# A change to a kernel

A Trainium2 kernel in raw Bass. Each change is traced through the code before it is run; then its result is given, and at the end why.

## The inputs

From the reference program:

~~~python
kernel_name = 'mk_gps_d1_gnn_r32_a1e355'
~~~

The reference program's inputs, by name, type and shape:

~~~text
x: float32 [3125, 256]
src: int32 [50000]
dst: int32 [50000]
edge_weight: float32 [50000]
L0_gnn_W: float32 [512, 256]
L0_gnn_b: float32 [256]
L0_mix_w_qkv: float32 [768, 256, 5]
L0_mix_bn_gamma: float32 [768]
L0_mix_bn_beta: float32 [768]
L0_mix_w_dw: float32 [768, 1, 5]
L0_mix_w_pw: float32 [768, 32, 1]
L0_mix_w_res: float32 [256, 512, 1]
L0_mix_b_res: float32 [256]
L0_ffn_Wr: float32 [256, 8]
L0_ffn_br: float32 [8]
L0_ffn_ln_g: float32 [8, 256]
L0_ffn_ln_b: float32 [8, 256]
L0_ffn_W1: float32 [8, 256, 1024]
L0_ffn_b1: float32 [8, 1024]
L0_ffn_W2: float32 [8, 1024, 256]
L0_ffn_b2: float32 [8, 256]
~~~

## The kernel

This version passes the check below. Parts that the changes do not touch are left out, as marked.

~~~python
from contextlib import ExitStack
import numpy as np
import concourse.bass as bass
from concourse import mybir
ALU = mybir.AluOpType
ACT = mybir.ActivationFunctionType
AX = mybir.AxisListType.X
F32 = mybir.dt.float32
BF16 = mybir.dt.bfloat16
F16 = mybir.dt.float16
I32 = mybir.dt.int32
I16 = mybir.dt.int16
ds = bass.ds
N, C, E = 3125, 256, 50000
T = 125
NT = N // T
EC = E // T
KC = 20
# ... lines 19 to 26 stand in the diff
assert NK * KC == EC and KG <= 128
GM = (EC * T + NT * (GE - 1)) // GE
EB = -(-GM // BG)
SB = -(-GM // EG)
EU = SB + NT - 1
EN = 2 * EU
UP = 228
RS = 8
RL = 3
BQ = 100
assert SB <= 2 * BQ and EU <= UP and UP % 12 == 0
SPARE = 2 * BQ * EG
MID = float(KG * GE // 2)
Q3 = 768
OC = Q3 // 128
NG = 16
TC = 500
NE, H = 8, 1024
TB = (2 * N + NE * 127) // 128
# ... lines 46 to 49 left out
WIDE = 6
# ... lines 51 to 53 left out
SR = 8
# ... lines 55 to 67 left out
MAXNORM = float(np.float32(1.0 - 1e-5))
REACH = float(np.arctanh(np.float64(MAXNORM)))
# ... lines 70 to 92 left out
def build(nc, io):
    with ExitStack() as ctx:
        def sb(name, shape, dt=F32):
            return ctx.enter_context(nc.sbuf_tensor(name, shape, dt))
        def sem(name):
            return ctx.enter_context(nc.semaphore(name))
        A = sb("arena_a", [128, OC * N])
        CC = sb("arena_c", [128, NT * C + 2 * N + GR * C])
        D = sb("arena_d", [128, 4 * H])
        ED = sb("arena_e", [128, 4 * H])
        X = sb("x", [128, NT, C])
# ... lines 104 to 109 left out
        def cutter(area):
            at = [0]
            def cut(n, dt=F32):
                a = area[:, at[0]:at[0] + n]
                at[0] += n
                return a if dt == F32 else a.bitcast(dt)
            return cut
        HC = A[:, :].rearrange("p (j n) -> p j n", j=OC)
# ... lines 118 to 121 left out
        HT = S.rearrange("p (k n) -> p k n", k=2)
        R = CC[:, NT * C + 2 * N:]
        ring = R.rearrange("p (g c) -> p g c", g=GR)
        W2 = CC[:, 0:NE * 8 * C].rearrange("p (e k c) -> p e k c", e=NE, k=8)
        cut = cutter(small)
# ... lines 127 to 136 left out
        b1T = cut(8 * NE).rearrange("p (j e) -> p j e", j=8)
        b1c = [cut(8) for _ in range(2)]
        ones3 = cut(64, BF16)
        (rstd, s1, nrm, sq_h, sq_s, cc_, epsc, o2, f2, tmpa, tmpb, tmpc, wgt1, wgt2, scl, hbias, rs1,
         root) = [cut(NT)[0:T, :] for _ in range(18)]
        stats = cut(NT * 6)[0:T, :].rearrange("p (t k) -> p t k", t=NT)
        mean_, var_ = [cut(NT)[0:T, :] for _ in range(2)]
        prod = A[0:T, 0:NT * EC // 2].bitcast(F16).rearrange("p (t c k) -> p t c k", t=NT, c=KC)
        cut = cutter(A[:, NT * EC // 2:])
        same = cut((KC - 1) * EC // 2, BF16)[0:T, :].rearrange("p (s n) -> p s n", s=KC - 1)
        tile_c = cut(EC // 2, BF16)[0:T, :]
        pc = cut(EC)[0:T, :]
        e_q = cut(EC // 2, BF16)[0:T, :]
        member = A[0:T, NT * EC:NT * EC + NT * EC // 2].bitcast(BF16).rearrange("p (t c k) -> p t c k", t=NT, c=KC)
        cut = cutter(A)
        hotq = [cut(NQ * KC // 2, BF16)[0:T, :].rearrange("p (a q c) -> p a q c", q=NQ, c=2) for _ in range(2)]
        hotf = [cut(NF * NQ * KC // 2, BF16)[0:T, :].rearrange("p (a n c) -> p a n c", n=NF * NQ, c=2) for _ in range(2)]
# ... lines 154 to 159 stand in the diff
        hb = [cut(C)[0:T, :] for _ in range(2)]
        ybuf = [cut(C)[0:T, :] for _ in range(2)] + [R[0:T, 2700 + C * s:2700 + C * s + C] for s in range(YB - 2)]
        cut = cutter(ED)
        field = cut(NF * EC // 2, BF16)[0:T, :].rearrange("p (f c) -> p f c", f=NF)
        iota_c = cut(128 * 4 // 2, BF16)[0:T, :].rearrange("p (n c) -> p n c", c=4)
        staged = cut(NK * GE * NF // 2)
        ebase = staged[0:T, 0:NT * NK // 2].bitcast(F16)
        stage = staged.bitcast(BF16).rearrange("p (k n) -> p k n", k=NK)
        didx = cut(NK, I32)
        keep_on = cut((NK - 1) * NT // 2 + 1, BF16)[:, 0:(NK - 1) * NT].rearrange("p (k t) -> p k t", t=NT)
        carry = [cut(GE * NF // 2, BF16)[0:NT, :] for _ in range(2)]
        gfirst_t = cut(NK)[0:NT, :]
        cut = cutter(ED[:, 3700:])
        trow, srow, nrow = [cut(n, I32) for n in (UP // 4, UP // 3, UP // 3)]
        cut = cutter(A[:, 11500:])
        iota_u, ubase, usb = [cut(UP) for _ in range(3)]
        ustep, ufrac, uneed = [cut(UP // 2, BF16)[0:NT, :] for _ in range(3)]
        usel = cut(UP, BF16).rearrange("p (q u) -> p q u", q=2)
        udiag = cut(3 * NT)[0:NT, :].rearrange("p (k t) -> p k t", k=3)
        ucol = cut(3)[0:NT, :]
        utile, uneed_f, upack = [cut(UP)[0:1, :] for _ in range(3)]
        place_hot = A[0:NT, 10000:10000 + NK * 64].bitcast(BF16).rearrange("p (k n) -> p k n", k=NK)
        cut = cutter(ED)
        recs_raw = cut(4 * 128 * NF // 2, BF16)[0:BQ, :].rearrange("p (q e f) -> p q e f", q=2, f=NF)
        wcols = cut(2 * UP)
# ... lines 185 to 190 stand in the diff
        cut = cutter(R)
        cut(2 * EC)
        gcmp = cut(NK * NT).rearrange("p (k t) -> p k t", k=NK)
        in_tile, in_chunk = [cut(NT * NK) for _ in range(2)]
        assert 2 * EC + 3 * NK * NT <= 2700
        cut = cutter(R[:, GR * C - 256:])
        ident_b, tri_b, ones_b = [cut(64, BF16) for _ in range(3)]
# ... lines 198 to 203 stand in the diff
        tot_b = cut(NT * NK // 2, BF16)[0:T, :]
        dest, over_, spare, keep = [cut(NK) for _ in range(4)]
        dumped = cut(NK)
        nblk, bcum = [cut(NT) for _ in range(2)]
        u3 = cut(3 * NT).rearrange("p (k t) -> p k t", k=3)
        ucum = cut(NT)
        cut = cutter(D)
        wq = cut(2 * Q3).rearrange("p (k c) -> p k c", k=2)
        bd = cut(OC * 128).rearrange("p (j c) -> p j c", j=OC)
        wres = cut(4 * C).rearrange("p (k c) -> p k c", k=4)
        bres = cut(C)[0:T, :]
        iota_g = D[:, 4096 - T * 4:4096].bitcast(BF16).rearrange("p (n c) -> p n c", c=8)
        cut = cutter(D)
        oT = [cut(500).rearrange("p (k n) -> p k n", k=4) for _ in range(2)]
        osq = cut(512)[0:T, :]
        cut = cutter(bn)
        dw, gamma, beta, bna, bnb, bnt = [cut(OC) for _ in range(6)]
        bst = cut(42 * OC).rearrange("p (j i k) -> p j i k", j=OC, i=7)
        bmv = cut(2 * OC).rearrange("p (j k) -> p j k", j=OC)
        cut = cutter(S)
# ... lines 224 to 228 left out
        cut = cutter(D)
        zT = [cut(2 * T).rearrange("p (k n) -> p k n", k=2) for _ in range(2)]
        cut = cutter(D)
# ... lines 232 to 237 left out
        cut = cutter(D)
        gel = [cut(H) for _ in range(2)]
        W1b = [a.rearrange("p (k h) -> p k h", k=2) for a in (D[:, 2 * H:4 * H], ED[:, 0:2 * H])]
        xsb = [ED[:, 2880 + ZW * s:2880 + ZW * s + ZW] for s in range(4)]
        cut = cutter(node)
        xeT = [cut(2 * 128).rearrange("p (k n) -> p k n", k=2) for _ in range(2)]
        ysb = [cut(C) for _ in range(2)]
        cut = cutter(ED)
# ... lines 246 to 257 left out
        cut = cutter(bn)
        fetch, home = [cut(TB, I32) for _ in range(2)]
# ... lines 260 to 264 left out
        expert_row = CC[:, NE * 8 * C:NE * 8 * C + TB].bitcast(I32)
        ps = ctx.enter_context(nc.psum_tensor("ps", [128, 8, 512], F32))
        psf = ps[:, :, :].rearrange("p b n -> p (b n)")
        def unit_sums(u):
            return ps[0:T, 6 + u % 2, 0:C]
        ld_src, ld_edges, ld_w, ld_bd = sem("ld_src"), sem("ld_edges"), sem("ld_w"), sem("ld_bd")
        ld_x = [sem(f"ld_x{u}") for u in range(5)]
        ld_g = sem("ld_g")
        zeroed, bd_zeroed = sem("zeroed"), sem("bd_zeroed")
        filled = sem("filled")
        pool_c = sem("pool_c")
        dve_step, pool_step = sem("dve_step"), sem("pool_step")
        row_in = sem("row_in")
        row_out = sem("row_out")
        act_go = sem("act_go")
        mix_added, m_gb = sem("mixing_added"), sem("m_gb")
        mixed = sem("mixed")
        ft_ready, f2_ready = sem("ft_ready"), sem("f2_ready")
        e_tile, e_mem, e_pairs, e_field = sem("edge_tiles"), sem("edge_members"), sem("edge_pairs"), sem("edge_fields")
# ... lines 284 to 289 stand in the diff
        e_dest, e_hot, e_mm, e_stage = sem("edge_dest"), sem("edge_hot"), sem("edge_sort_mm"), sem("edge_staged")
        e_scat, e_tr, e_rec = sem("edge_scattered"), sem("edge_transposed"), sem("edge_records")
        u_steps, u_mm, u_rows = sem("unit_steps"), sem("unit_mm"), sem("unit_rows")
        landed, freed = sem("superblocks_landed"), sem("superblocks_free")
        ln_ready, hb_ready = sem("ln_ready"), sem("hb_ready")
        tp_done, tp_evac = sem("tp_done"), sem("tp_evac")
        y_mm, y_ready, acc_ready, acc_init = sem("y_mm"), sem("y_ready"), sem("acc_ready"), sem("acc_init")
        y_out = [sem(f"y_stored{k}") for k in range(YB)]
        qk_mm, qk_act, qk_dve = sem("qk_mm"), sem("qk_act"), sem("qk_dve")
        bn_ready, hc_ready, bd_ready = sem("bn_ready"), sem("hc_ready"), sem("bd_ready")
        p_h, p_s, a_h, a_s, a_root = sem("mix_h"), sem("mix_s"), sem("mix_h_out"), sem("mix_s_out"), sem("mix_root")
        v_eps, a_den, v_at = sem("mix_eps"), sem("mix_den"), sem("mix_attention")
        p_tr, a_oT, a_sq, p_ft, a_out = sem("mix_tr"), sem("mix_oT"), sem("mix_sq"), sem("mix_ft"), sem("mix_out")
        recs_in = sem("recs_in")
        gix_ready = sem("gix_ready")
        gth = [sem(f"gathered{k}") for k in range(GR)]
        hot_ready, selm, g_mm, g_acc = sem("selection_hot"), sem("selection_ready"), sem("g_mm"), sem("g_acc")
        n_x, n_v, n_p = sem("node_rows"), sem("node_stats"), sem("node_rows_of_pool")
# ... lines 308 to 323 left out
        def _(sp):
# ... lines 325 to 333 left out
            sp.wait_ge(zeroed, 1 + SPARE // BQ // BG)
            sp.dma_start(io["rec_d"][0:SPARE, :].rearrange("(p j) f -> p (j f)", p=BQ), zero[0:BQ, :].bitcast(BF16)).then_inc(filled, 16)
# ... lines 336 to 354 left out
            sp.dma_start(recs_raw.rearrange("p q e f -> p q (e f)")[:, 0, :],
                         io["rec_d"][0:SPARE, :].rearrange("(q p g) n -> p q (g n)", q=2, p=BQ)[:, 0, :]).then_inc(recs_in, 16)
# ... lines 357 to 396 left out
            sp.dma_start(b2s, io["b2"].partition_broadcast(128)).then_inc(b_in, 16)
            out_t = io["out"][0:N, :].rearrange("(t p) c -> p t c", p=T)
            for u in range(5):
                t = 5 * u
                sp.dma_start(out_t[0:112, t:t + 5, :], X[0:112, t:t + 5, :]).then_inc(base_out, 16)
                sp.dma_start(out_t[112:T, t:t + 5, :], X[112:T, t:t + 5, :]).then_inc(base_out, 16)
        @block.gpsimd
        def _(pool):
            P = nc.gpsimd
            count = [0]
            def chain(ins):
                count[0] += 1
                ins.then_inc(pool_step, 1)
                pool.wait_ge(pool_step, count[0])
            P.iota(iota, [[1, 128]], base=0, channel_multiplier=0, allow_small_or_imprecise_dtypes=True).then_inc(pool_c, 1)
            P.iota(pcol, [[0, 1]], base=0, channel_multiplier=1, allow_small_or_imprecise_dtypes=True).then_inc(pool_c, 1)
            for mask, n in ((in_tile, NK), (in_chunk, NT)):
                m3 = mask.rearrange("p (a b) -> p a b", b=n)
# ... lines 415 to 424 stand in the diff
            P.iota(iota_c, [[1, 128], [0, 4]], base=0, channel_multiplier=0, allow_small_or_imprecise_dtypes=True).then_inc(pool_c, 1)
            P.iota(iota_g, [[1, T], [0, 8]], base=0, channel_multiplier=0, allow_small_or_imprecise_dtypes=True).then_inc(pool_c, 1)
            P.memset(zero, 0.0).then_inc(zeroed, 1)
            pool.wait_ge(zeroed, 1)
            empty = zero.bitcast(I16).rearrange("p (b g e f) -> p b (g e) f", g=BG, e=GE, f=NF)
            for b in range(SPARE // BQ // BG):
                P.iota(empty[:, b, :, 0], [[1, 128]], base=CODE + 512 * b, channel_multiplier=0, allow_small_or_imprecise_dtypes=True).then_inc(zeroed, 1)
            kt = "p (k t) -> p k t"
            gfirst_k, gcum_k, koff_k, delta_k = [a.rearrange(kt, k=NK) for a in (gfirst, gcum, koff, delta)]
            step_k = gcum2.rearrange("p (t k) -> p k t", t=NT)
            pool.wait_ge(e_groups, 1)
            pool.wait_ge(pool_c, 10)
            places = pcol.to_broadcast([128, NK])
            P.tensor_scalar(gcmp, gfirst_k, pcol, None, ALU.is_le)
            P.tensor_scalar(over_, gcum_k[:, :, NT - 1], pcol, None, ALU.is_le)
            chain(P.tensor_tensor(spare, spare, places, ALU.subtract))
            pool.wait_ge(e_part, 1)
            chain(P.tensor_tensor(over_[:, 0:NK - 1], over_[:, 0:NK - 1], dumped[:, 0:NK - 1], ALU.add))
            P.tensor_scalar(keep, over_, -1.0, 1.0, ALU.mult, ALU.add)
            chain(P.tensor_tensor(spare, spare, over_, ALU.mult))
            P.tensor_tensor(spare, spare, places, ALU.add)
            pool.wait_ge(e_small, 1)
            chain(P.tensor_tensor(delta_k, nblk.unsqueeze(1).to_broadcast([128, NK, NT]), step_k, ALU.subtract))
            P.tensor_copy(koff_k[:, :, 0:1], delta_k[:, :, 0:1])
            chain(P.tensor_tensor(koff_k[:, :, 1:NT], delta_k[:, :, 1:NT], delta_k[:, :, 0:NT - 1], ALU.subtract))
            chain(P.tensor_tensor(gcmp, gcmp, koff_k, ALU.mult))
            pool.sem_inc(e_offs, 1)
            P.iota(iota_u, [[1, UP]], base=0, channel_multiplier=0, allow_small_or_imprecise_dtypes=True).then_inc(pool_c, 1)
            for k in range(1, NK):
                P.tensor_scalar(place_hot[:, k, :], iota[0:NT, :], gfirst_t[:, k:k + 1], None, ALU.is_equal).then_inc(e_place, 1)
# ... lines 455 to 460 left out
            P.memset(bd, 0.0).then_inc(bd_zeroed, 1)
            for k in range(YB):
                pool.wait_ge(y_out[k], 16 * len(range(k, NT, YB)))
            pool.wait_ge(gix_ready, 1)
            for b in range(EB):
# ... lines 466 to 469 left out
                at = (2 * (b // 2 // BQ) + b % 2) * BQ + b // 2 % BQ
                pool.indirect_dma_start(ring[:, b % GR, :], None, io["y_d"],
                                        bass.IndirectOffsetOnAxis(gix[:, at:at + 1], 0)).then_inc(gth[b % GR], 16)
            pool.wait_ge(g_acc, EU)
            pool.wait_ge(mixed, 1)
            for t in range(2, NT, 3):
                chain(P.tensor_scalar(ACC[:, t, :], ACC[:, t, :], 0.0, None, ALU.max))
                P.tensor_tensor(X[0:T, t, :], ACC[:, t, :], X[0:T, t, :], ALU.add).then_inc(n_p, 1)
            lift = [T, NT, NE]
            pool.wait_ge(gate_w, 1)
            P.tensor_tensor(lg, oh1, wgt1.unsqueeze(2).to_broadcast(lift), ALU.mult)
            chain(P.tensor_tensor(cand, oh2, wgt2.unsqueeze(2).to_broadcast(lift), ALU.mult))
            P.tensor_tensor(gates[:, :, 0:NE], lg, cand, ALU.add).then_inc(g_ready, 1)
# ... lines 483 to 503 left out
        def _(pe):
            pe.wait_ge(e_mem, 1)
            for c in range(KC):
                mm = nc.tensor.matmul(ps[0:T, 0, 0:NT * NK], ident_b[0:T, 0:T], member[:, :, c, :], start=(c == 0), stop=(c == KC - 1))
            mm.then_inc(e_cnt, 1)
            pe.wait_ge(e_pairs, 1)
            for d in range(1, KC):
                lo = NK * d if d > 1 else 0
                nc.tensor.matmul(ps[0:T, 3, lo:EC], ident_b[0:T, 0:T], same[:, d - 1, lo:EC], start=(d == 1), stop=False)
# ... lines 513 to 516 left out
            def turn(t):
                pe.wait_ge(hb_ready, t + 1)
                need(pe, tp_evac, t - 1)
                for k in range(2):
                    mm = nc.tensor.transpose(ps[:, 4 - 2 * (t % 2), 128 * k:128 * k + T],
                                             hb[t % 2][:, 128 * k:128 * k + 128], ident[0:T, 0:T])
                mm.then_inc(tp_done, 1)
            def nodes(t):
# ... lines 525 to 527 left out
                for k in range(2):
                    mm = nc.tensor.matmul(ps[0:T, 5 + t % 3, :], HT[:, k, T * t:T * t + T], gnn2[:, k, :], start=(k == 0), stop=(k == 1))
                mm.then_inc(y_mm, 1)
# ... lines 531 to 537 left out
            for u in range(5):
                pe.wait_ge(e_prod, u + 1)
                for t in range(5 * u, 5 * u + 5):
                    mm = nc.tensor.matmul(ps[0:T, 3, 0:EC], ident_h[0:T, 0:T], prod[:, t, :, :].rearrange("p c k -> p (c k)"),
                                          start=False, stop=(t == NT - 1))
            mm.then_inc(e_slot, 1)
            for t in range(EARLY, AHEAD):
                tile(t)
            for k in range(NK):
                pe.wait_ge(e_hot, k + 1)
                need(pe, e_stage, k - 1)
                for c in range(KC):
                    mm = nc.tensor.matmul(ps[:, k % 2, 0:NF * NQ], hotp[k % 2][:, c // 4, :, c % 4], hotf[k % 2][:, c // 2, :, c % 2],
                                          start=(c == 0), stop=(k == 0 and c == KC - 1))
                    if k >= 1 and c == KC // 2:
# ... lines 553 to 556 left out
                        nc.tensor.matmul(ps[0:NT, 3, 0:NF * NQ], keep_on[:, k - 1, :], stage[:, k - 1, :], start=True, stop=True).then_inc(e_left, 1)
                if k >= 1:
                    pe.wait_ge(e_place, k)
                    pe.wait_ge(e_carry, k)
                    mm = nc.tensor.matmul(ps[:, k % 2, 0:NF * NQ], place_hot[:, k, :],
                                          carry[(k - 1) % 2], start=False, stop=True)
                mm.then_inc(e_mm, 1)
                for t in range(tiles_to(k), tiles_to(k + 1)):
                    tile(t)
            pe.wait_ge(u_steps, 1)
            pe.wait_ge(e_carry, NK - 1)
            pe.wait_ge(tp_evac, NT)
            nc.tensor.matmul(ps[:, 3, 0:UP], ones_b[0:NT, :], ustep, start=True, stop=True)
            nc.tensor.matmul(ps[:, 3, UP:2 * UP], ones_b[0:NT, :], ufrac, start=True, stop=True)
            nc.tensor.matmul(ps[:, 4, 0:UP], ones_b[0:NT, :], uneed, start=True, stop=True).then_inc(u_mm, 1)
            pe.wait_ge(e_stage, NK)
            pe.wait_ge(recs_in, 32)
            psb = psf[:, 0:256].bitcast(BF16)
            for q in range(2):
                for j in range(2):
                    at = 128 * (2 * q + j)
                    mm = nc.tensor.transpose(psb[:, at:at + BQ], recs_raw[:, q, 128 * j:128 * j + 128, 0], ident_b[0:BQ, 0:BQ])
            mm.then_inc(e_tr, 1)
# ... lines 580 to 589 stand in the diff
            blocks = {}
            def sum_edges(u):
                if u % 3 == 0:
                    packed = pe.value_load(srow[0:1, u // 3:u // 3 + 1], min_val=0, max_val=2 ** 24 - 1)
                    for i in range(3):
                        blocks[u + i] = pe.compute_val((packed >> 8 * i) & 255)
                s = blocks.pop(u)
                at = nc.s_assert_within(pe.compute_val((s & (RS - 1)) * 2), 0, GR - 2,
                                        skip_runtime_bounds_check_because="three bits, doubled")
                pe.wait_ge(landed, pe.compute_val(s + 1))
                pe.wait_ge(selm, 2 * u + 2)
                need(pe, g_acc, u - 1)
                for j in range(2):
                    mm = nc.tensor.matmul(unit_sums(u), sel[(2 * u + j) % SR], ring[:, ds(at + j, 1), :].rearrange("p a c -> p (a c)"),
                                          start=(j == 0), stop=(j == 1))
                mm.then_inc(g_mm, 1)
            pe.wait_ge(ld_w, 16 * 11)
            def project(n):
# ... lines 608 to 610 left out
                for k in range(2):
                    mm = nc.tensor.matmul(ps[:, j, 0:w], wq[:, k, 128 * j:128 * j + 128], HT[:, k, i * TC:i * TC + w],
                                          start=(k == 0), stop=(k == 1))
                mm.then_inc(qk_mm, 1)
# ... lines 615 to 619 left out
            def channel_rows(t):
# ... lines 621 to 623 left out
                for j in range(OC):
                    mm = nc.tensor.transpose(psf[0:T, 128 * j:128 * j + 128], HC[:, j, T * t:T * t + T], ident)
                mm.then_inc(p_h, 1)
            def channel_sums(t):
                pe.wait_ge(bd_ready, 1)
                need(pe, a_s, t)
                for j in range(OC):
                    mm = nc.tensor.matmul(psf[0:T, 1024 + 128 * j:1152 + 128 * j], HC[:, j, T * t:T * t + T], bd[:, j, :],
                                          start=True, stop=True)
                mm.then_inc(p_s, 1)
            def mix_transpose(t):
                pe.wait_ge(v_at, 5 * (t + 1))
                need(pe, a_oT, t)
                for k in range(4):
                    mm = nc.tensor.transpose(ps[:, 4, 128 * k:128 * k + T], o[t % 2][:, 128 * k:128 * k + 128], ident[0:T, 0:T])
                mm.then_inc(p_tr, 1)
            def mix_out(t):
                pe.wait_ge(a_oT, t + 1)
                need(pe, a_out, t)
                for k in range(4):
                    mm = nc.tensor.matmul(ps[0:T, 5, 0:C], oT[t % 2][:, k, :], wres[:, k, :],
                                          start=(k == 0), stop=(k == 3))
                mm.then_inc(p_ft, 1)
# ... lines 647 to 668 left out
            def logits(t):
                pe.wait_ge(z_T, t + 1)
                for k in range(2):
                    mm = nc.tensor.matmul(ps[0:T, 7, NE * t:NE * (t + WIDE)], zT[t % 2][:, k, :],
                                          Wr[:, k, :].unsqueeze(1).to_broadcast([128, WIDE, NE]), start=(k == 0), stop=(k == 1))
                mm.then_inc(z_lg, 1)
            def token_transposes(t):
# ... lines 676 to 680 left out
                for k in range(2):
                    mm = nc.tensor.transpose(ps[:, t % 2, 128 * k:128 * k + T], X[0:T, t, 128 * k:128 * k + 128], ident[0:T, 0:T])
                mm.then_inc(z_tr, 1)
# ... lines 684 to 693 left out
            for g in range(len(LA) - 1):
# ... lines 695 to 697 left out
                for i in range(4 * LA[g], min(4 * LA[g + 1], 2 * NT)):
                    a = i // 4 - LA[g]
                    mm = nc.tensor.matmul(ps[:, 2, 0:2 * TB], lists[g % 2][:, a, :, i % 4],
                                          owner[g % 2][:, a, 1:3, :, i % 4].rearrange("p f b -> p (f b)"),
                                          start=(i == 0), stop=(i == 2 * NT - 1))
                mm.then_inc(l_mm, 1)
            pe.wait_ge(w1_in, 16 * NE)
            pe.wait_ge(tok_slots, 1)
            def ex_x(b, s, r):
                need(pe, m_xn, b + 1)
                need(pe, m_xe, 2 * b)
                for k in range(2):
                    mm = nc.tensor.transpose(ps[:, 6, 128 * k:128 * k + 128], xsb[s][:, 128 * k:128 * k + 128], ident)
                mm.then_inc(m_xt, 1)
            def ex_1(b, s):
# ... lines 713 to 715 left out
                for j in range(8):
                    for k in range(2):
                        mm = nc.tensor.matmul(psf[:, 1024 * s + 128 * j:1024 * s + 128 * j + 128],
                                              W1b[s][:, k, 128 * j:128 * j + 128], xeT[s][:, k, :],
                                              start=(k == 0), stop=(k == 1))
                mm.then_inc(m_g1, 1)
            def ex_2(b, s, e):
# ... lines 723 to 725 left out
                for k in range(8):
                    mm = nc.tensor.matmul(out, gel[s][:, 128 * k:128 * k + 128], W2[:, ds(e, 1), k, :], start=(k == 0), stop=(k == 7))
                mm.then_inc(m_g2, 1)
# ... lines 729 to 742 left out
        def _(act):
            act.dma_start(src_i, io["src"].rearrange("(p c) -> p c", p=T)).then_inc(ld_src, 16)
            act.dma_start(dst_i, io["dst"].rearrange("(p c) -> p c", p=T)).then_inc(ld_edges, 16)
            act.dma_start(w_e, io["edge_weight"].rearrange("(p c) -> p c", p=T)).then_inc(ld_edges, 16)
# ... lines 747 to 775 left out
            def stage_out(k):
                act.wait_ge(e_mm, k + 1)
                nc.scalar.activation(stage[:, k, :].rearrange("p (e f) -> p f e", f=NF),
                                     ps[:, k % 2, 0:NF * NQ].rearrange("p (f q) -> p f q", f=NF), ACT.Copy).then_inc(e_stage, 1)
# ... lines 780 to 784 left out
            def carry_out(k):
                act.wait_ge(e_left, k + 1)
                nc.scalar.activation(carry[k % 2].rearrange("p (f e) -> p f e", f=NF),
                                     ps[0:NT, 3, 0:NF * NQ].rearrange("p (e f) -> p f e", f=NF), ACT.Copy).then_inc(e_carry, 1)
# ... lines 789 to 795 left out
            act.dma_start(recs_raw.rearrange("p q e f -> p q (e f)")[:, 1, :],
                          io["rec_d"][0:SPARE, :].rearrange("(q p g) n -> p q (g n)", q=2, p=BQ)[:, 1, :]).then_inc(recs_in, 16)
            act.wait_ge(gix_ready, 1)
            act.wait_ge(e_rec, 3)
            def select(b):
# ... lines 801 to 804 left out
                nc.scalar.activation(sel[b % SR], hot[b // 8 % 2][:, :, b % 8], ACT.Copy, scale=wcols[:, b:b + 1]).then_inc(selm, 1)
# ... lines 806 to 825 left out
            def rows_out(t):
                act.wait_ge(p_h, t + 1)
                need(act, v_at, 5 * (t - 1))
                h = psf[0:T, 0:Q3]
# ... lines 830 to 832 left out
            def sums_out(t):
                act.wait_ge(p_s, t + 1)
                s2 = psf[0:T, 1024:1024 + Q3]
# ... lines 836 to 912 left out
            def gelu(b, s, r):
# ... lines 914 to 916 left out
                for j in range(8):
                    ins = nc.scalar.activation(gel[s % 2][:, 128 * j:128 * j + 128],
                                               psf[:, 1024 * (s % 2) + 128 * j:1024 * (s % 2) + 128 * j + 128], ACT.Gelu,
# ... lines 920 to 931 left out
        def _(v):
            V = nc.vector
            count = [0]
            def chain(ins):
                count[0] += 1
                ins.then_inc(dve_step, 1)
                v.wait_ge(dve_step, count[0])
            V.memset(ones, 1.0)
            V.memset(ones3, 1.0)
            V.memset(ones_b, 1.0)
            v.wait_ge(pool_c, 2)
            V.tensor_scalar(tri_b, iota, pcol, None, ALU.is_gt)
            V.tensor_scalar(ident_b, iota, pcol, None, ALU.is_equal)
            V.tensor_scalar(ident_h, iota, pcol, None, ALU.is_equal)
            V.tensor_scalar(ident, iota, pcol, None, ALU.is_equal)
            v.wait_ge(ld_src, 16)
            chain(V.tensor_copy(src_f, src_i))
            chain(V.tensor_scalar(e1, src_f, 1.0 / T, down(T), ALU.mult, ALU.add))
            chain(V.tensor_scalar(tile_f, e1, ROUND, -ROUND, ALU.add, ALU.add))
            chain(V.tensor_copy(tile_c.rearrange("p (c k) -> p k c", c=KC), tile_f.rearrange("p (k c) -> p k c", k=NK)))
            for t in range(NT):
                hit = V.tensor_scalar(member[:, t, :, :].rearrange("p c k -> p (c k)"), tile_c, float(t), None, ALU.is_equal)
            hit.then_inc(e_mem, 1)
            V.memset(same[:, 0, 0:NK], 0.0)
# ... lines 956 to 964 stand in the diff
                    st = V.bn_stats(stats[:, t, :], X[0:T, t, :])
            chain(st)
            def layer_aggr():
                chain(V.tensor_tensor(tmpa, stats[:, :, 2], stats[:, :, 5], ALU.add))
                V.tensor_tensor(mean_, stats[:, :, 1], stats[:, :, 4], ALU.add)
                chain(V.tensor_tensor(tmpb, stats[:, :, 1], stats[:, :, 4], ALU.subtract))
                chain(V.scalar_tensor_tensor(tmpb, tmpb, 0.25, tmpb, ALU.mult, ALU.mult))
                chain(V.tensor_scalar(mean_, mean_, 0.5, None, ALU.mult))
                chain(V.scalar_tensor_tensor(var_, tmpa, 1.0 / C, tmpb, ALU.mult, ALU.add))
            layer_aggr()
            chain(V.tensor_scalar(tmpa, var_, LN_EPS, None, ALU.add))
            v.sem_inc(row_in, 1)
            tk = "p (t k) -> p t k"
            kt = "p (k t) -> p k t"
            v.wait_ge(e_cnt, 1)
            V.tensor_copy(tot_b, ps[0:T, 0, 0:NT * NK]).then_inc(e_totb, 1)
            v.wait_ge(row_out, 1)
            chain(V.reciprocal(rstd, nrm))
            chain(V.tensor_tensor(tmpa, var_, rstd, ALU.mult))
            V.scalar_tensor_tensor(tmpa, tmpa, float(C), rstd, ALU.mult, ALU.mult).then_inc(row_in, 1)
# ... lines 985 to 987 left out
            chain(V.tensor_tensor(delta, gcum2, ps[:, 2, 0:NT * NK], ALU.subtract))
# ... lines 989 to 1003 left out
            chain(V.tensor_tensor(sq_s, sq_s, s1, ALU.subtract))
# ... lines 1005 to 1015 left out
            chain(V.tensor_tensor(koff.rearrange("p (k t) -> p t k", k=NK), ng.rearrange(tk, t=NT), below.rearrange(tk, t=NT), ALU.subtract))
            chain(V.tensor_tensor_scan(gcum, in_chunk, koff, 0.0, ALU.mult, ALU.add))
            chain(V.tensor_tensor(gfirst, gcum, koff, ALU.subtract))
            chain(V.tensor_tensor(gcum2.rearrange(tk, t=NT), gfirst.rearrange("p (k t) -> p t k", k=NK), below.rearrange(tk, t=NT), ALU.subtract))
            chain(V.scalar_tensor_tensor(koff[0:T, :], gcum2[0:T, :], float(GE), before_[0:T, :], ALU.mult, ALU.add))
            chain(V.scalar_tensor_tensor(ebase, ps[0:T, 1, 0:NT * NK], -MID, koff[0:T, :], ALU.add, ALU.add))
            v.sem_inc(e_groups, 1)
            for u in range(5):
                V.tensor_tensor(prod[:, 5 * u:5 * u + 5, :, :], member[:, 5 * u:5 * u + 5, :, :],
                                ebase.rearrange(tk, t=NT)[:, 5 * u:5 * u + 5, :].unsqueeze(2).to_broadcast([T, 5, KC, NK]),
# ... lines 1026 to 1029 left out
            chain(V.tensor_tensor(nblk, bcum, nblk, ALU.subtract))
            v.sem_inc(e_small, 1)
            chain(V.tensor_tensor(ng_t[:, :, 0:NK - 1], ng_t[:, :, 0:NK - 1], below_t[:, :, 1:NK], ALU.subtract))
# ... lines 1033 to 1037 left out
            chain(V.tensor_tensor(own, gfirst_k[0:NT, :, :], ident[0:NT, 0:NT].unsqueeze(1).to_broadcast([NT, NK, NT]), ALU.mult))
            chain(V.tensor_reduce(gfirst_t, own, AX, ALU.add))
            v.sem_inc(e_part, 1)
            def slots(lo, hi):
                cols = slice(KC * lo, KC * hi)
                chain(V.tensor_scalar(pa.rearrange("p (k c) -> p k c", k=NK)[:, lo:hi, :],
                                      ps[0:T, 3, 0:EC].rearrange("p (c k) -> p k c", c=KC)[:, lo:hi, :], MID, None, ALU.add))
                chain(V.tensor_scalar(pb[:, cols], pa[:, cols], 1.0 / GE, down(GE), ALU.mult, ALU.add))
                chain(V.tensor_scalar(e_p[:, cols], pb[:, cols], ROUND, -ROUND, ALU.add, ALU.add))
                chain(V.scalar_tensor_tensor(e_q[:, cols], e_p[:, cols], -float(GE), pa[:, cols], ALU.mult, ALU.add))
            def unit_steps():
                first, odd, whole = [u3[:, i, :] for i in range(3)]
                chain(V.tensor_scalar(whole, bcum, 1.0 / EG, down(EG), ALU.mult, ALU.add))
                chain(V.tensor_scalar(whole, whole, ROUND, -ROUND, ALU.add, ALU.add))
                chain(V.scalar_tensor_tensor(odd, whole, float(EG), bcum, ALU.mult, ALU.is_lt))
                chain(V.tensor_tensor_scan(ucum, odd, odd, 0.0, ALU.add, ALU.max))
                chain(V.tensor_tensor(first, whole, ucum, ALU.add))
                chain(V.tensor_tensor(udiag, u3[0:NT, :, :], ident[0:NT, 0:NT].unsqueeze(1).to_broadcast([NT, 3, NT]), ALU.mult))
                chain(V.tensor_reduce(ucol, udiag, AX, ALU.add))
                v.wait_ge(pool_c, 11)
                V.tensor_scalar(ustep, iota_u[0:NT, :], ucol[:, 0:1], None, ALU.is_ge)
                V.tensor_scalar(ufrac, iota_u[0:NT, :], ucol[:, 0:1], ucol[:, 1:2], ALU.is_ge, ALU.mult)
                chain(V.tensor_scalar(uneed, iota_u[0:NT, :], ucol[:, 2:3], ucol[:, 1:2], ALU.is_ge, ALU.mult))
# ... lines 1061 to 1067 stand in the diff
                chain(V.tensor_scalar(usb, usb, SB - 1.0, None, ALU.min))
                V.tensor_scalar(usel[:, 0, :], usb, pcol, None, ALU.is_equal)
                V.tensor_scalar(usel[:, 1, :], usb, pcol2, None, ALU.is_equal)
                by3 = [a[0:1, :].rearrange("p (a d) -> p a d", d=3) for a in (usb, uneed_f)]
                for a, out in zip(by3, (srow, nrow)):
                    pk = upack[:, 0:UP // 3]
                    chain(V.scalar_tensor_tensor(pk, a[:, :, 2], 256.0, a[:, :, 1], ALU.mult, ALU.add))
                    chain(V.scalar_tensor_tensor(out[0:1, :], pk, 256.0, a[:, :, 0], ALU.mult, ALU.add))
                by4 = utile.rearrange("p (a d) -> p a d", d=4)
                pk = upack[:, 0:UP // 4]
                chain(V.scalar_tensor_tensor(pk, by4[:, :, 3], 32.0, by4[:, :, 2], ALU.mult, ALU.add))
                chain(V.scalar_tensor_tensor(pk, pk, 32.0, by4[:, :, 1], ALU.mult, ALU.add))
                chain(V.scalar_tensor_tensor(trow[0:1, :], pk, 32.0, by4[:, :, 0], ALU.mult, ALU.add))
                v.sem_inc(u_rows, 1)
            v.wait_ge(e_slot, 1)
            v.wait_ge(e_field, 3)
            v.wait_ge(pool_c, 10)
            slots(0, 2)
            for k in range(NK):
                cols = slice(KC * k, KC * k + KC)
                h = k % 2
                need(v, e_mm, k - 1)
                V.tensor_tensor(hotp[h], e_p[:, cols].rearrange("p (a c) -> p a c", c=4).unsqueeze(2).to_broadcast([T, KC // 4, 128, 4]),
                                iota_c.unsqueeze(1).to_broadcast([T, KC // 4, 128, 4]), ALU.is_equal)
                two = [T, KC // 2, NQ, 2]
                chain(V.tensor_tensor(hotq[h], e_q[:, cols].rearrange("p (a c) -> p a c", c=2).unsqueeze(2).to_broadcast(two),
                                      iota_c[:, 0:NQ, 0:2].unsqueeze(1).to_broadcast(two), ALU.is_equal))
                for f in range(NF):
                    last = V.tensor_tensor(hotf[h][:, :, NQ * f:NQ * f + NQ, :], hotq[h],
                                           field[:, f, cols].rearrange("p (a c) -> p a c", c=2).unsqueeze(2).to_broadcast(two), ALU.mult)
                last.then_inc(e_hot, 1)
                if k == 1:
                    slots(2, NK)
                    v.sem_inc(e_read, 1)
                    v.wait_ge(e_offs, 1)
                    chain(V.tensor_reduce(dest, gcmp, AX, ALU.add))
                    chain(V.tensor_tensor(dest, dest, keep, ALU.mult))
                    V.tensor_tensor(didx, dest, spare, ALU.add).then_inc(e_dest, 1)
                if k == 2:
                    unit_steps()
            unit_rows()
            v.wait_ge(ld_g, 48)
            v.wait_ge(acc_ready, NT)
            v.wait_ge(e_scat, 16 * NK)
            HB = NT // 2
            def bias(lo, hi):
                V.tensor_tensor(ACC[:, lo:hi, :], ACC[:, lo:hi, :], bg[0:T, :].unsqueeze(1).to_broadcast([T, hi - lo, C]),
                                ALU.add).then_inc(acc_init, 1)
# ... lines 1116 to 1132 stand in the diff
                if 8 * n >= EN:
                    return
                need(v, selm, min(8 * (n - 1), EN))
                V.tensor_tensor(hot[n % 2], rowb[:, 8 * n:8 * n + 8].unsqueeze(1).to_broadcast([128, T, 8]), iota_g,
                                ALU.is_equal).then_inc(hot_ready, 1)
            hots(0)
            hots(1)
            bias(HB, NT)
            v.wait_ge(acc_init, 2)
            rows = {}
            def digits(u):
                if u % 4 or u >= EU:
                    return
                packed = v.value_load(trow[0:1, u // 4:u // 4 + 1], min_val=0, max_val=32 ** 4 - 1)
                for i in range(min(4, EU - u)):
                    rows[u + i] = v.compute_val((packed >> 5 * i) & 31)
            def add_sums(u):
# ... lines 1150 to 1186 left out
            V.tensor_tensor(bnb, beta, bnb, ALU.subtract).then_inc(bn_ready, 1)
# ... lines 1188 to 1207 left out
            def products(t):
# ... lines 1209 to 1211 left out
                V.tensor_tensor(grouped(o[t % 2]), grouped(rden), ksum.unsqueeze(2).to_broadcast([T, NG, 32]), ALU.mult).then_inc(v_at, 1)
# ... lines 1213 to 1289 left out
            V.tensor_copy(iota_4, iota[0:T, :].unsqueeze(2).to_broadcast([T, 128, 4]))
# ... lines 1291 to 1295 left out
            V.tensor_copy(tile_b[:, 0:2 * NT].rearrange("p (t c) -> p t c", c=2), iota[0:T, 0:NT].unsqueeze(2).to_broadcast([T, NT, 2]))
            V.tensor_scalar(emin, iota[0:T, 0:NE], -100.0, None, ALU.add)
            V.tensor_scalar(pone, pcol, 1.0, None, ALU.add)
            chain(V.tensor_scalar(ppad, pcol, float(N + 1), None, ALU.add))
# ... lines 1300 to 1307 left out
            chain(V.tensor_tensor(part, mean_.unsqueeze(2).to_broadcast(lift),
                                  ps[0:T, 3, 0:NE].unsqueeze(1).to_broadcast(lift), ALU.mult))
            chain(V.tensor_tensor(part, part, rstd.unsqueeze(2).to_broadcast(lift), ALU.mult))
            chain(V.tensor_tensor(part, br[0:T, :].unsqueeze(1).to_broadcast(lift), part, ALU.subtract))
            v.wait_ge(z_lg, NT)
            chain(V.tensor_tensor(lg, ps[0:T, 7, 0:NT * NE].rearrange("p (t e) -> p t e", t=NT), rstd.unsqueeze(2).to_broadcast(lift), ALU.mult))
            chain(V.tensor_tensor(lg, lg, part, ALU.add))
            eidx = iota[0:T, 0:NE].unsqueeze(1).to_broadcast(lift)
            eneg = emin.unsqueeze(1).to_broadcast(lift)
            def best(values, m, idx, hot):
                chain(V.tensor_reduce(m, values, AX, ALU.max))
                chain(V.tensor_tensor(t1, values, m.unsqueeze(2).to_broadcast(lift), ALU.is_equal))
                chain(V.scalar_tensor_tensor(t1, t1, -100.0, eidx, ALU.mult, ALU.add))
                chain(V.tensor_reduce(idx, t1, AX, ALU.min))
                chain(V.tensor_tensor(hot, eneg, idx.unsqueeze(2).to_broadcast(lift), ALU.is_equal))
# ... lines 1323 to 1326 left out
            V.tensor_tensor(e21, m2, m1, ALU.subtract).then_inc(row_in, 1)
# ... lines 1328 to 1338 left out
            V.tensor_tensor(pos, cs, ps[0:T, 0, 0:200], ALU.subtract)
            chain(V.tensor_tensor(adj8, bend, bexp, ALU.subtract))
            chain(V.scalar_tensor_tensor(cand, adj8.unsqueeze(1).to_broadcast(lift), 128.0, pos.rearrange("p (e t) -> p t e", e=NE),
# ... lines 1342 to 1349 left out
            def columns(a, g):
                n = LA[g + 1] - LA[g]
                return a[:, 4 * LA[g]:4 * LA[g + 1]].rearrange("p (a c) -> p a c", c=4).unsqueeze(2), n
            def slot_lists(g):
                need(v, l_mm, g - 1)
                sp_, n = columns(slot_p, g)
                V.tensor_tensor(lists[g % 2][:, 0:n, :, :], sp_.to_broadcast([T, n, 128, 4]),
                                iota_4.unsqueeze(1).to_broadcast([T, n, 128, 4]), ALU.is_equal)
                sq_, n = columns(slot_q, g)
                V.tensor_tensor(owner[g % 2][:, 0:n, 0, :, :], sq_.to_broadcast([T, n, TB, 4]),
                                iota_4[:, 0:TB, :].unsqueeze(1).to_broadcast([T, n, TB, 4]), ALU.is_equal).then_inc(l_hot, 1)
            def slot_tiles(g):
                v.wait_ge(l_hot, g + 1)
                tb_, n = columns(tile_b, g)
                V.tensor_tensor(owner[g % 2][:, 0:n, 2, :, :], owner[g % 2][:, 0:n, 0, :, :], tb_.to_broadcast([T, n, TB, 4]),
# ... lines 1365 to 1370 left out
            def block_experts():
                chain(V.tensor_tensor(bcmp, iota[0:1, 0:TB].unsqueeze(2).to_broadcast([1, TB, NE]),
                                      bend[0:1, :].unsqueeze(1).to_broadcast([1, TB, NE]), ALU.is_ge))
# ... lines 1374 to 1385 left out
            chain(V.scalar_tensor_tensor(lcol, ps[:, 2, TB:2 * TB], float(T), ocol, ALU.mult, ALU.add))
# ... lines 1387 to 1435 left out
def kernel(x, src, dst, edge_weight, L0_gnn_W, L0_gnn_b, L0_mix_w_qkv, L0_mix_bn_gamma, L0_mix_bn_beta,
# ... lines 1437 to 1455 left out
    io["rec_d"] = nc.dram_tensor("rec_d", (SPARE + NK * 128, GE * NF), BF16, kind="Internal").ap()
# ... lines 1457 to 1459 left out
~~~

## The check

Each version is built for the chip and then run in the instruction-level simulator with its race detector on. The run must end, and the outputs must be finite and agree with the reference within bounds. A version can fail by a data race, a semaphore race, a deadlock, NaN or inf, wrong values, a read of memory that it has not written, or a refusal by the build. The simulator fills memory that was never written with NaN and refuses most reads of bytes that still belong to an earlier tile.

## Change 1, to the kernel above

~~~diff
--- before.py
+++ after.py
@@ -19,8 +19,11 @@
 NK = EC // KC
 GE = 32
 NQ = GE
-NF = 5
-CODE = 0x3000
+NF = 4
+CODE = 0x1000
+ROW = 0xFFF
+TOP = 0x3000
+LOW = 0x3FFF
 EG = 8
 BG = 128 // GE
 KG = (KC * T + 2 * NT * (GE - 1)) // GE
@@ -154,6 +157,7 @@
         cut = cutter(A[:, 15000:])
         src_i, dst_i = [cut(EC, I32)[0:T, :] for _ in range(2)]
         w_e, src_f, tile_f, e1 = [cut(EC)[0:T, :] for _ in range(4)]
+        w_bits = w_e.bitcast(I32)
         zero = S[:, 3750:3750 + SPARE // BQ * GE * NF // 2]
         cut = cutter(A[:, 15000:])
         hotp = [cut(64 * KC, BF16)[0:T, :].rearrange("p (a n c) -> p a n c", n=128, c=4) for _ in range(2)]
@@ -185,6 +189,9 @@
         gix = cut(4 * BQ, I32)
         rowb = cut(UP, BF16)
         cut = cutter(ED)
+        code = [cut(2 * UP, I32) for _ in range(2)]
+        code += [a[:, 0:2 * UP].bitcast(I32) for a in (ED[:, 2108:2656], ED[:, 2656:3656])]
+        cut = cutter(ED)
         hot = [cut(T * 4, BF16).rearrange("p (n c) -> p n c", c=8) for _ in range(2)]
         cut = cutter(ED[:, 2656:])
         sel = [cut(T) for _ in range(SR)]
@@ -198,6 +205,9 @@
         ident_h = cut(64, F16)
         cut = cutter(R)
         pa, pb = [cut(EC)[0:T, :] for _ in range(2)]
+        cut = cutter(R)
+        bits = [cut(EC, I32)[0:T, :] for _ in range(3)] + [w_bits]
+        codes = [field[:, f, :].bitcast(I16) for f in range(NF)]
         e_p = bn[0:T, 40:40 + EC // 2].bitcast(BF16)
         cut = cutter(D)
         ng, gcum, gcum2, gfirst, koff, delta = [cut(NT * NK) for _ in range(6)]
@@ -284,6 +294,7 @@
         e_part, e_read, e_place = sem("edge_partial_groups"), sem("edge_places_read"), sem("edge_first_places")
         e_left, e_carry = sem("edge_groups_left"), sem("edge_groups_carried")
         e_offs = sem("edge_offsets")
+        e_bits = sem("edge_weight_bits")
         e_cnt, e_totb, e_pre = sem("edge_counts"), sem("edge_counts_copied"), sem("edge_prefixes")
         e_groups, e_small = sem("edge_groups"), sem("edge_tile_totals")
         e_prod, e_slot = sem("edge_products"), sem("edge_slots_summed")
@@ -415,10 +426,9 @@
                 P.memset(m3[:, :, 0:1], 0.0).then_inc(pool_c, 1)
                 P.memset(m3[:, :, 1:n], 1.0).then_inc(pool_c, 1)
             pool.wait_ge(ld_edges, 32)
-            chain(P.tensor_copy(field[:, 2, :], w_e))
-            chain(P.tensor_tensor(w_e, w_e, field[:, 2, :], ALU.subtract))
-            chain(P.tensor_copy(field[:, 3, :], w_e))
-            P.tensor_tensor(field[:, 4, :], w_e, field[:, 3, :], ALU.subtract).then_inc(e_field, 1)
+            pool.wait_ge(e_bits, 1)
+            P.tensor_scalar(codes[2], bits[2], float(CODE), None, ALU.add)
+            P.tensor_scalar(codes[3], bits[3], float(CODE), None, ALU.add).then_inc(e_field, 1)
             P.iota(pcol2, [[0, 1]], base=BQ, channel_multiplier=1, allow_small_or_imprecise_dtypes=True).then_inc(pool_c, 1)
             P.iota(spare, [[128, NK]], base=SPARE, channel_multiplier=1,
                    allow_small_or_imprecise_dtypes=True).then_inc(pool_c, 1)
@@ -580,10 +590,10 @@
             pe.wait_ge(u_rows, 1)
             pe.wait_ge(y_ready, NT)
             pe.wait_ge(acc_ready, NT)
-            for f in range(1, NF):
+            for f in range(NF):
                 for j in range(2):
                     for q in range(2):
-                        mm = nc.tensor.matmul(ps[:, (1, 2, 5, 6)[f - 1], UP * j:UP * j + UP], recs_raw[:, q, 128 * j:128 * j + 128, f],
+                        mm = nc.tensor.matmul(ps[:, (1, 2, 5, 6)[f], UP * j:UP * j + UP], recs_raw[:, q, 128 * j:128 * j + 128, f],
                                               usel[0:BQ, q, :], start=(q == 0), stop=(q == 1))
             mm.then_inc(e_tr, 1)
             pe.wait_ge(e_rec, 3)
@@ -956,9 +966,6 @@
             for d in range(1, KC):
                 pair_ = V.tensor_tensor(same[:, d - 1, NK * d:EC], tile_c[:, NK * d:EC], tile_c[:, 0:EC - NK * d], ALU.is_equal)
             pair_.then_inc(e_pairs, 1)
-            V.tensor_scalar(field[:, 1, :].bitcast(I16), src_i, float(CODE), None, ALU.add).then_inc(e_field, 1)
-            v.wait_ge(ld_edges, 32)
-            V.tensor_scalar(field[:, 0, :].bitcast(I16), dst_i, float(CODE), None, ALU.add).then_inc(e_field, 1)
             for u in range(5):
                 v.wait_ge(ld_x[u], 32)
                 for t in range(5 * u, 5 * u + 5):
@@ -1061,7 +1068,7 @@
                 v.sem_inc(u_steps, 1)
             def unit_rows():
                 v.wait_ge(u_mm, 1)
-                V.tensor_scalar(ubase, ps[:, 3, 0:UP], float(T), float(CODE), ALU.mult, ALU.add)
+                V.tensor_scalar(ubase, ps[:, 3, 0:UP], float(T), None, ALU.mult)
                 V.tensor_scalar(utile, ps[0:1, 3, 0:UP], NT - 1.0, None, ALU.min)
                 V.tensor_tensor(uneed_f, iota_u[0:1, :], ps[0:1, 4, 0:UP], ALU.add)
                 chain(V.tensor_tensor(usb, iota_u, ps[:, 3, UP:2 * UP], ALU.subtract))
@@ -1116,17 +1123,26 @@
             bias(0, HB)
             v.wait_ge(e_tr, 1)
             gix4 = gix.rearrange("p (q n) -> p q n", q=4)
-            V.tensor_scalar(gix4, psf[:, 0:256].bitcast(I16).rearrange("p (q n) -> p q n", q=4)[:, :, 0:BQ], -float(CODE), 0.0,
-                            ALU.add, ALU.max).then_inc(gix_ready, 1)
+            chain(V.tensor_scalar(gix4, psf[:, 0:256].bitcast(I16).rearrange("p (q n) -> p q n", q=4)[:, :, 0:BQ], -float(CODE), 0.0,
+                                  ALU.add, ALU.max))
+            V.tensor_scalar(gix, gix, ROW, None, ALU.bitwise_and).then_inc(gix_ready, 1)
             v.wait_ge(e_tr, 2)
             by_unit = "p (u j) -> p j u"
-            w2_, row2 = wcols.rearrange(by_unit, j=2), rowb.rearrange(by_unit, j=2)
-            row_codes = ps[:, 1, 0:2 * UP].bitcast(I16).rearrange("p (j u h) -> p j u h", j=2, h=2)[:, :, :, 1]
-            parts = [ps[:, k, 0:2 * UP].rearrange("p (j u) -> p j u", j=2) for k in (2, 5, 6)]
-            V.tensor_tensor(row2, row_codes, ubase.unsqueeze(1).to_broadcast([128, 2, UP]), ALU.subtract)
-            chain(V.tensor_copy(w2_, parts[0]))
-            chain(V.tensor_tensor(w2_, w2_, parts[1], ALU.add))
-            chain(V.tensor_tensor(w2_, w2_, parts[2], ALU.add))
+            w2_, row2 = wcols.bitcast(I32).rearrange(by_unit, j=2), rowb.rearrange(by_unit, j=2)
+            both = [a.rearrange("p (j u) -> p j u", j=2) for a in code]
+            def unpack(f):
+                raw = ps[:, (1, 2, 5, 6)[f], 0:2 * UP].bitcast(I16).rearrange("p (n h) -> p n h", h=2)[:, :, 1]
+                return V.tensor_scalar(code[f], raw, -float(CODE), 0.0, ALU.add, ALU.max)
+            for f in (1, 0, 2):
+                unpack(f)
+            chain(unpack(3))
+            V.scalar_tensor_tensor(code[3], code[3], 14, code[2], ALU.logical_shift_left, ALU.bitwise_or)
+            V.tensor_scalar(code[0], code[0], 12, 28, ALU.logical_shift_right, ALU.logical_shift_left)
+            chain(V.tensor_scalar(code[2], code[1], 12, 30, ALU.logical_shift_right, ALU.logical_shift_left))
+            V.tensor_tensor(code[0], code[0], code[2], ALU.bitwise_or)
+            chain(V.tensor_scalar(code[1], code[1], ROW, None, ALU.bitwise_and))
+            V.tensor_tensor(row2, both[1], ubase.unsqueeze(1).to_broadcast([128, 2, UP]), ALU.subtract)
+            chain(V.tensor_tensor(w2_, both[3], both[0], ALU.bitwise_or))
             v.wait_ge(gix_ready, 1)
             v.sem_inc(e_rec, 3)
             def hots(n):
~~~

### Trace

1. The hunks in order.
 - Constants: NF 5 to 4, CODE 0x3000 to 0x1000; new ROW, TOP, LOW.
 - w_bits: an int32 view of w_e in arena A.
 - code[0..3]: int32 views of ED.
 - bits[0..2]: cut from R; bits[3] is w_bits. codes[f]: int16 views of field.
 - A new semaphore, e_bits.
 - Pool: four float split instructions become a wait on e_bits and two tensor_scalar adds into codes[2] and codes[3].
 - PE: the record matmuls run f = 0..3 over banks 1, 2, 5, 6.
 - Vector: both tensor_scalar writes of field[:, 1] and field[:, 0] are removed, with the ld_edges wait between them.
 - unit_rows: ubase loses CODE.
 - gix: masked with ROW. The decode of codes into row2 and w2_ is rewritten.

2. Shapes after NF = 4. SPARE = 2*100*8 = 1600. zero has 16*32*4/2 = 1024 fp32 columns, or 2048 int16. The view `(b g e f)` takes 4*32*4 = 512 per b, so b = 4, and SPARE // BQ // BG = 16 // 4 = 4. The loop bases are 0x1000 + 512*b. A matmul output of NF*NQ = 128 fp32 columns fits one bank. rec_d rows and recs_raw both use NF. These shapes agree.

3. Views of code. code[0] is ED 0:456 and code[1] is 456:912. ED[:, 2108:2656] has 548 columns and ED[:, 2656:3656] has 1000, both at least 456. ED has 4096. Nothing is out of bounds.

4. Views of bits. R starts with bits[0] at 0:400, bits[1] at 400:800 and bits[2] at 800:1200. gcmp is at 800:1300, so bits[2] shares its bytes. Pool would read bits[2] before its own later write of gcmp, and between the two it waits for `zeroed` on a later memset of its own, so the overlap is in order on that engine.
 pa and pb lie on bits[0] and bits[1]; they are written only in slots(), after `v.wait_ge(e_field, 3)`.

5. Who writes bits[0], bits[1] and bits[2]? The diff names them in the definition and in the two Pool reads `bits[2]` and `bits[3]`. No `+` line writes any of them. Under another name, pa and pb (V, in slots) and gcmp (Pool, after e_groups) are later uses. bits[3] aliases w_e, which the DMA on ACT fills. So the producer of bits[2] is missing from every changed line; whether that read is ever reached depends on the wait before it.

6. Who increments e_bits? The line `e_bits = sem("edge_weight_bits")` is added by this diff, so the previous version had no such name. An unchanged omitted line that used it would have been a NameError in a version that passes. Every use must therefore be in a `+` line. The only other one is `pool.wait_ge(e_bits, 1)`.
 Could a hunk be missing? The offsets are +3 after hunk 1, +4 at 185, +7 at 198, +10 at 284, +11 at 415, +10 at 580 and 956, +7 at 1061 and 1116. The headers read 154/157, 185/189, 198/205, 284/294, 415/426, 580/590, 956/966, 1061/1068, 1116/1123. All agree, so no hunk is hidden between them. e_bits stays at 0.

7. Pool, run by hand. It issues iota, pcol and the mask memsets, and passes `pool.wait_ge(ld_edges, 32)` when the dst and weight DMAs land. Then it needs e_bits >= 1 with the value at 0. It stops there. The codes[2] write, pcol2, spare, iota_c, iota_g, zero and everything after are never issued. So the unwritten bits[2] is not read.

8. Is e_field affected separately? Before, V incremented it twice (field 1 and field 0) and Pool once, for 3. Both V increments are removed; Pool's single one remains. `v.wait_ge(e_field, 3)` is unchanged ahead of slots(0, 2). Even with Pool moving, the printed increments would reach 1. Omitted lines cannot supply the other two: in the passing version they would have made the total 5, and the two removed writes are exactly those whose completion the 3 stood for. This is a second permanent stop.

9. Who else waits behind Pool? SP waits `zeroed` for 1 + 4 = 5, which never begins. V waits `pool_c` for 10, and PE waits e_hot for k + 1. PE passes e_hot only after V issues hotp and the hotf products, and V is stopped at e_field. All of them lead back to step 7.

10. Could another failure come earlier in time? The removed `v.wait_ge(ld_edges, 32)` stood before bn_stats on X, which has its own `v.wait_ge(ld_x[u], 32)`. V's early writes include src_f, tile_f, e1, tile_c, member, same, stats and the counts. Does any of them touch dst_i or w_e at A 15000 and on without that wait? src_i to e1 occupy 15000:17400, with dst_i and w_e at 15400:16200 and src_f, tile_f and e1 after them. prod ends at 5000. member spans 10000:15000. The cut holding same and tile_c starts at 5000 with same taking 19*200 = 3800 columns, then tile_c 200, pc 400 and e_q 200, ending at 9600. No overlap with the DMA landing area. hotp starts at 15000 too, but its writes come after the e_field wait.

11. Legality of the new instructions. The integer adds on Pool use SBUF operands only. The V bitwise and shift instructions work on int32 SBUF tiles; the Trainium skill's page on DVE scalar operands and raw-bit mode says AND, OR and logical shifts are exact on the 32-bit lane. The reads of raw codes from PSUM are int16 at 2-byte alignment, which the PSUM page allows for reads, and each takes one PSUM input. No refusal is visible. One further semaphore is small against the 256 on the core, of which some are reserved.

12. The decode is never reached. Its content: codes[0] and codes[1] would also be unwritten, since both V writes are gone. That fault sits behind the stop.

13. Ranking. The unincremented e_bits stops Pool on every schedule, and the e_field target of 3 with one increment left stops V on every schedule. The unwritten bits and codes would be read only past those waits. The forecast is a hang, met before any wrong or unwritten data is consumed.

Verdict before the run: it deadlocks (chance of passing: 2 in 100).

### Result

The version deadlocked.

~~~text
DeadlockException: Deadlock detected!
simulate(): machine quiescent with 16 timeline(s) still parked — deadlock:
  The program has branches, so an instruction said to be still to come may never run.
  Core 0: PL is stuck at I-2803 (TensorScalarPtr, ker
~~~

## Trying a fix

Steps 5 to 8 found it. `PL`, Pool in the cut message, is parked behind `e_bits`, which nothing raises. Vector must supply `bits[0]` to `bits[3]`, the `e_bits` increment, the two missing `codes` writes, and the other two `e_field` increments, where the change removed their predecessors.

~~~diff
--- before.py
+++ after.py
@@ -967,4 +967,14 @@
                 pair_ = V.tensor_tensor(same[:, d - 1, NK * d:EC], tile_c[:, NK * d:EC], tile_c[:, 0:EC - NK * d], ALU.is_equal)
             pair_.then_inc(e_pairs, 1)
+            v.wait_ge(ld_edges, 32)
+            V.tensor_scalar(bits[0], w_bits, 16, TOP, ALU.logical_shift_right, ALU.bitwise_and)
+            V.tensor_scalar(bits[1], w_bits, 18, TOP, ALU.logical_shift_right, ALU.bitwise_and)
+            chain(V.tensor_scalar(bits[2], w_bits, LOW, None, ALU.bitwise_and))
+            V.tensor_tensor(bits[0], bits[0], dst_i, ALU.bitwise_or)
+            V.tensor_tensor(bits[1], bits[1], src_i, ALU.bitwise_or)
+            chain(V.tensor_scalar(bits[3], bits[3], 14, LOW, ALU.logical_shift_right, ALU.bitwise_and))
+            v.sem_inc(e_bits, 1)
+            V.tensor_scalar(codes[1], bits[1], float(CODE), None, ALU.add).then_inc(e_field, 1)
+            V.tensor_scalar(codes[0], bits[0], float(CODE), None, ALU.add).then_inc(e_field, 1)
             for u in range(5):
                 v.wait_ge(ld_x[u], 32)
~~~

Pool is released after all four pieces exist, and `e_field` reaches 3. Weight bits 0 to 13, 14 to 27, 28 to 29 and 30 to 31 match the decoder's shifts; the largest code, 0x4FFF, is a finite bf16 pattern. `chain` orders the reads before `bits[3]` overwrites the weight. The remaining risk is the decoder, which never ran, and left-out early users of `R`. A pass is likelier than not. Chance of passing: 80 in 100.

The patched version failed with a data race.

~~~text
RaceCondition: Single-core race (core 0)
WRITE(arena_e) without proper synchronization with prior op READ(arena_e) which is DVE instruction #308, but this WRITE is only synchronized with DVE instructions through #307.
Prior Instruction I-18898 : DVE TensorScalarPtr wait:S[dve_step]>=97 out=[dt.int32@arena_e_set+2656:[[4096, 128], [1, 456]]] in=[dt.int32@arena_e_set+2656:[[4096, 128], [1, 456]], 14, dt.int32@arena_e_set+2108:[[4096, 128], [1, 456]]] op0=AluOpType.logical_shift_left reverse0=False op1=AluOpType.bitwise_or reverse1=False apply_transpose=False is_tensor_scalar_addr=False is_scalar_tensor_tensor=True is_tensor_tensor_scan=False negate_second_output=False 
[cut]
~~~

### A second try, on top of the first

The deadlock is gone, and a race it hid now shows in the change's decoder. The prior read, DVE instruction #308, is the `scalar_tensor_tensor` that shifts `code[3]` (offset 2656) by 14 and reads `code[2]` (offset 2108). Only `chain(unpack(3))` before it was awaited, which gives "through #307". Two instructions on, `code[2]` is rewritten from `code[1]` with no further wait. The message is cut before it names the write, but that is the next printed write to either range outside #308 itself. The `code[2]` line waits only after its own write. A repair must make the shift complete before `code[2]` is reused, so `chain` goes on the shift. The other in-place reuses hold: `code[1]` is masked after its reader was chained, and `hots` writes after the chained `w2_`.

~~~diff
--- before.py
+++ after.py
@@ -1147,5 +1147,5 @@
                 unpack(f)
             chain(unpack(3))
-            V.scalar_tensor_tensor(code[3], code[3], 14, code[2], ALU.logical_shift_left, ALU.bitwise_or)
+            chain(V.scalar_tensor_tensor(code[3], code[3], 14, code[2], ALU.logical_shift_left, ALU.bitwise_or))
             V.tensor_scalar(code[0], code[0], 12, 28, ALU.logical_shift_right, ALU.logical_shift_left)
             chain(V.tensor_scalar(code[2], code[1], 12, 30, ALU.logical_shift_right, ALU.logical_shift_left))
~~~

The wait on `dve_step` now stands between the read of `code[2]` in #308 and its rewrite, so that pair is ordered. `chain` keeps its own count, and no printed wait names a fixed `dve_step` value. What remains is the rest of the decoder: the shifts' values, `row2`, `wcols` read as fp32, and the reuse of `code[3]` by `sel`, which waits for `e_rec`. Those read consistently, so a pass is likely. Chance of passing: 84 in 100.

The patched version passed the check.

The runs confirm both repairs: the producer hunk removed the deadlock, and the wait on the shift removed the race; the patched version was not run on a chip. The outputs agree within bounds, which fits the split of the weight bits but does not test every bit. The patch cures both faults and keeps the encoding. The `code[0]` shift now also waits, though only the rewrite of `code[2]` needs the order.

## Why change 1 failed

The rule comes from the code: a wait on a count that nothing raises never ends. Before the change Pool split the weight itself, so a wait for the `ld_edges` loads was enough, and two Vector increments and one of Pool made up the 3 of `e_field`. A chip would hang as well (not run); the Trainium skill's page on debugging hangs lists unsatisfiable semaphore waits as a usual cause.

The race has its own rule: the race detector wants a Vector instruction's earlier read known complete, through a wait or an explicit drain, before its bytes are rewritten, even on one engine. The old decoder put `chain` on each step into `w2_`.

The trace in hindsight. The forecast was right. Step 6 decided it: a name first created by the change can be incremented only in an added line, and none does so. Its hunk offsets, from +3 to +11 and back to +7, recount correctly, but they rule out only a hidden change in the number of lines: a hunk that replaced lines one for one would leave them as they are, so "no hunk is hidden" goes too far. Step 8 rightly found the second stop, 1 increment against 3, which the patched version removes by restoring the two Vector increments. Steps 5 and 12 noted the missing writers of `bits[0]` to `bits[2]` and of `codes`, which the repair supplies; step 5 names the load that fills `bits[3]` but misses that its shift and mask are absent too.

The result shows Pool stuck, as one of 16 parked timelines; the part of the message printed does not show the `e_field` stop separately. Step 9 goes too far in leading all the waits back to step 7, since Vector's stop at `e_field` would outlast Pool's release. Step 12 names the unwritten codes but misses the unordered reuse of `code[2]` in the same decode, which the first try's run brought out. Step 4 leans on left-out lines when it says pa and pb are written only in slots(), and the verdict does not need it.

To carry over. When a change adds a wait on a new semaphore, find the added line that increments it, and recount every old wait whose increments were removed. Then trace the code behind the stop too, since a deadlock can hide a race there.
